# Layer-2 matmul split into fp32r high and low parts on two of every three steps, with the attention mixing divided between GpSimd and Vector

A Trainium2 kernel in raw Bass, reviewed for correctness before it was run.

## The reference

~~~python
import numpy as np
import jax
import jax.numpy as jnp
def _softmax(x, axis=-1):
    return jax.nn.softmax(x, axis=axis)
def _gelu(x):
    return jax.nn.gelu(x, approximate=True)
def _silu(x):
    return jax.nn.silu(x)
def _sigmoid(x):
    return jax.nn.sigmoid(x)
def _layernorm(x, axis=-1, eps=1e-05):
    m = jnp.mean(x, axis=axis, keepdims=True)
    v = jnp.var(x, axis=axis, keepdims=True)
    return (x - m) / jnp.sqrt(v + eps)
def _scatter_add(tgt, idx, src, axis=0):
    return tgt.at[idx].add(src)
def _segment_sum(src, seg, n):
    return jax.ops.segment_sum(src, seg, n)
kernel_name = 'mk_rec_standalone_d1_rec_r8_ede5ce'
def setup_inputs(seed: int=0):
    np.random.seed(seed)
    _w = jnp.asarray
    def _rec_inputs():
        import jax
        import jax.numpy as jnp
        _rk = jax.random.key(seed)
        r_mask = jax.random.randint(jax.random.fold_in(_rk, 1), (512, 200), 0, 2, jnp.int32)
        return r_mask
    r_mask = _rec_inputs()
    def _L0_rec_setup():
        import jax, jax.numpy as jnp
        import numpy as np
        B, S, D = (512, 200, 64)
        POS_DIM = 2
        H1, H2 = (80, 40)
        NEG_INF = -1000000000.0
        key = jax.random.key(seed)
        ks = jax.random.split(key, 12)
        scale = lambda fan_in: 1.0 / np.sqrt(fan_in)
        return {'sequence_emb': jax.random.normal(ks[0], (B, S, D), dtype=jnp.float32), 'target_emb': jax.random.normal(ks[1], (B, D), dtype=jnp.float32), 'mask': jax.random.randint(ks[2], (B, S), 0, 2, dtype=jnp.int32), 'pos_emb': jax.random.normal(ks[3], (S, POS_DIM), dtype=jnp.float32) * 0.02, 'proj_w': jax.random.normal(ks[4], (D + POS_DIM, D), dtype=jnp.float32) * scale(D + POS_DIM), 'proj_b': jnp.zeros((D,), dtype=jnp.float32), 'w1': jax.random.normal(ks[5], (4 * D, H1), dtype=jnp.float32) * scale(4 * D), 'b1': jnp.zeros((H1,), dtype=jnp.float32), 'w2': jax.random.normal(ks[6], (H1, H2), dtype=jnp.float32) * scale(H1), 'b2': jnp.zeros((H2,), dtype=jnp.float32), 'w3': jax.random.normal(ks[7], (H2, 1), dtype=jnp.float32) * scale(H2), 'b3': jnp.zeros((1,), dtype=jnp.float32)}
    _L0_rec_all = _L0_rec_setup()
    _L0_rec_in = {k: v for k, v in _L0_rec_all.items() if k in ('sequence_emb', 'target_emb', 'pos_emb', 'proj_w', 'proj_b', 'w1', 'b1', 'w2', 'b2', 'w3', 'b3')}
    del _L0_rec_all
    return {'r_mask': r_mask, 'L0_rec_sequence_emb': _L0_rec_in['sequence_emb'], 'L0_rec_target_emb': _L0_rec_in['target_emb'], 'L0_rec_pos_emb': _L0_rec_in['pos_emb'], 'L0_rec_proj_w': _L0_rec_in['proj_w'], 'L0_rec_proj_b': _L0_rec_in['proj_b'], 'L0_rec_w1': _L0_rec_in['w1'], 'L0_rec_b1': _L0_rec_in['b1'], 'L0_rec_w2': _L0_rec_in['w2'], 'L0_rec_b2': _L0_rec_in['b2'], 'L0_rec_w3': _L0_rec_in['w3'], 'L0_rec_b3': _L0_rec_in['b3']}
def reference(r_mask, L0_rec_sequence_emb, L0_rec_target_emb, L0_rec_pos_emb, L0_rec_proj_w, L0_rec_proj_b, L0_rec_w1, L0_rec_b1, L0_rec_w2, L0_rec_b2, L0_rec_w3, L0_rec_b3):
    import jax
    import jax.numpy as jnp
    def _L0_rec_ref(sequence_emb, target_emb, mask, pos_emb, proj_w, proj_b, w1, b1, w2, b2, w3, b3):
        import jax, jax.numpy as jnp
        import numpy as np
        B, S, D = (512, 200, 64)
        POS_DIM = 2
        H1, H2 = (80, 40)
        NEG_INF = -1000000000.0
        tgt = jnp.broadcast_to(target_emb[:, None, :], (B, S, D))
        pos = jnp.broadcast_to(pos_emb[None, :, :], (B, S, POS_DIM))
        tgt = jnp.concatenate([tgt, pos], axis=-1) @ proj_w + proj_b
        din = jnp.concatenate([tgt, sequence_emb, tgt - sequence_emb, tgt * sequence_emb], axis=-1)
        h = jax.nn.sigmoid(din @ w1 + b1)
        h = jax.nn.sigmoid(h @ w2 + b2)
        score = (h @ w3 + b3)[..., 0]
        score = jnp.where(mask == 0, jnp.float32(NEG_INF), score)
        attn = jax.nn.softmax(score, axis=-1)
        return jnp.einsum('bs,bsd->bd', attn, sequence_emb)
    y = _L0_rec_ref(L0_rec_sequence_emb, L0_rec_target_emb, r_mask, L0_rec_pos_emb, L0_rec_proj_w, L0_rec_proj_b, L0_rec_w1, L0_rec_b1, L0_rec_w2, L0_rec_b2, L0_rec_w3, L0_rec_b3)
    return y
_drawn_inputs = setup_inputs
def setup_inputs(seed=0):
    import zlib
    import numpy as np
    out = dict(_drawn_inputs(seed))
    spreads = {'L0_rec_proj_b': (0.0, 2.0), 'L0_rec_b1': (0.0, 2.0), 'L0_rec_b2': (0.0, 2.0)}
    factors = {'L0_rec_pos_emb': 64.0}
    for name, (base, spread) in spreads.items():
        noise = np.random.default_rng([zlib.crc32(name.encode()), seed]).standard_normal(out[name].shape)
        drawn = base * np.exp(spread * noise) if base else spread * noise
        out[name] = jnp.asarray(drawn.astype(out[name].dtype))
    for name, factor in factors.items():
        out[name] = (out[name] * factor).astype(out[name].dtype)
    return out
~~~

## The kernel before

This version passed the check below.

~~~python
import concourse.bass as bass
from concourse import mybir
from contextlib import ExitStack
def din_attention_program(nc, r_mask, seq, target, pos_emb, proj_w, proj_b, w1, b1, w2, b2, w3, b3, out):
    fp32 = mybir.dt.float32
    fp32r = mybir.dt.float32r
    i32 = mybir.dt.int32
    ALU = mybir.AluOpType
    ACT = mybir.ActivationFunctionType
    AX = mybir.AxisListType
    B, S, D = seq.shape
    H1, H2 = w2.shape
    POS = pos_emb.shape[1]
    P = 128
    Q = B // P
    BLK = 12
    TRI = 3
    K2 = BLK // TRI
    NBLK = -(-S // BLK)
    LASTN = S - (NBLK - 1) * BLK
    NTRI = -(-S // TRI)
    SPAD = NBLK * BLK
    NEG_INF = -1000000000.0
    LOWEST = -3.0e38
    BODY = 3 * BLK
    LOOP0 = 20
    TURNS = (S - LOOP0) // BODY
    LOOP1 = LOOP0 + TURNS * BODY
    END = S + 34
    SEQ_LAG, PROD_LAG, L1_LAG, ADD_LAG, HID_LAG, L2_LAG, H2_LAG, L3_LAG = 1, 2, 5, 6, 7, 8, 9, 11
    ROWS_LAG, TR_LAG, SOFT_LAG, EXP_LAG, MIX_LAG = 23, 24, 25, 27, 27
    SUM_LAG = (29, 30, 31, 31)
    MASK_SLOT = 14
    NX, NZ, NH, NG = 6, 3, 4, 2
    RING = 3
    seq_v = seq.rearrange("(p q) s d -> p q s d", q=Q)
    mask_v = r_mask.rearrange("(p q) s -> p q s", q=Q)
    tgt_v = target.rearrange("(p q) d -> p q d", q=Q)
    out_v = out.rearrange("(p q) d -> p q d", q=Q)
    ctx = ExitStack()
    with ctx:
        ctx.enter_context(nc.allow_non_contiguous_dma(reason="a few small vectors and the transposed position table"))
        def sb(name, shape, dt=fp32):
            return ctx.enter_context(nc.sbuf_tensor(name, shape, dt))
        def ps(name):
            return ctx.enter_context(nc.psum_tensor(name, [P, 512], fp32))
        def sem(name):
            return ctx.enter_context(nc.semaphore(name))
        seq_sb = [sb(f"seq_sb{r}", [P, Q, BLK, D]) for r in range(RING)]
        mask_i = sb("mask_i", [P, Q, S], i32)
        tgt_sb = sb("tgt_sb", [P, Q, D])
        pos_t = sb("pos_t", [POS, S])
        proj_t2 = sb("proj_t2", [D, 2, D])
        proj_p2 = sb("proj_p2", [POS, 2, D])
        proj_b2 = sb("proj_b2", [P, 1])
        w1_sb = sb("w1_sb", [P, 4, H1])
        w1a, w1b, w1c, w1d = (w1_sb[:, n, :] for n in range(4))
        b1_sb = sb("b1_sb", [H1, 1])
        w2_raw = sb("w2_raw", [H1, H2])
        b2_3 = sb("b2_3", [TRI * H2, 1])
        w3_raw = sb("w3_raw", [H2, 1])
        b3_sb = sb("b3_sb", [BLK, 1])
        ident = sb("ident", [P, P])
        ones = sb("ones", [P, BLK])
        w_add = sb("w_add", [P, 2, H1])
        w_tgt = sb("w_tgt", [P, H1])
        tgt_t = sb("tgt_t", [D, 512])
        T2 = sb("T2", [P, 512])
        P_t = sb("P_t", [D, S])
        w_mul = sb("w_mul", [P, SPAD])
        U = sb("U", [H1, 512])
        V = sb("V", [P, SPAD])
        w2h = sb("w2h", [H1, TRI, H2])
        w2s = sb("w2s", [P, TRI, TRI * H2])
        w3s = sb("w3s", [P, K2, BLK])
        w3p = sb("w3p", [P, K2, 2, BLK], fp32r)
        w3h = sb("w3h", [H2, 1])
        bias2 = sb("bias2", [TRI * H2, 1])
        bias3 = sb("bias3", [2 * BLK, 1])
        keep = sb("keep", [P, Q, S])
        sunk = sb("sunk", [P, Q, S])
        W = [sb(f"W{r}", [P, BLK, H1]) for r in range(RING)]
        Vb = [sb(f"Vb{r}", [P, BLK]) for r in range(RING)]
        X = [sb(f"X{r}", [P, 512]) for r in range(NX)]
        Z = [sb(f"Z{r}", [H1, 512]) for r in range(NZ)]
        Hid = [sb(f"Hid{r}", [P, 512]) for r in range(NH)]
        G = [sb(f"G{r}", [P, 512]) for r in range(NG)]
        Ghi = [sb(f"Ghi{r}", [P, 512], fp32r) for r in range(NG)]
        Glo = [sb(f"Glo{r}", [P, 512], fp32r) for r in range(NG)]
        rows = sb("rows", [P, 512])
        masked = sb("masked", [P, Q, BLK + 1])
        shifted = sb("shifted", [P, Q, BLK + 1])
        new_max = sb("new_max", [P, Q, 1])
        E = sb("E", [P, Q, BLK + 1])
        mix = sb("mix", [P, Q, BLK + 1, D + 1])
        acc = sb("acc", [P, Q, D + 1])
        inv = sb("inv", [P, Q, 1])
        result = sb("result", [P, Q, D])
        pT = [ps(f"pT{i}") for i in range(2)]
        pL1 = [ps(f"pL1{i}") for i in range(2)]
        pL2 = [ps(f"pL2{i}") for i in range(2)]
        pL3 = ps("pL3")
        pSc = ps("pSc")
        s_seq = [sem(f"seq_loaded{r}") for r in range(RING)]
        s_in = sem("inputs_loaded")
        s_small = sem("small_loaded")
        s_tiny = sem("small_loaded_by_gpsimd")
        s_mask = sem("mask_loaded")
        s_keep = sem("mask_factors")
        s_zero = sem("w3_cleared")
        s_set = sem("gpsimd_setup")
        s_pset = sem("tensor_setup")
        s_vset = sem("vector_setup")
        s_aset = sem("scalar_setup")
        s_tr = sem("pair_transposed")
        s_copy = sem("seq_copied")
        s_prod = sem("product_written")
        s_w3 = sem("w3_split")
        s_w = sem("weights_built")
        s_wstep = sem("weights_step")
        s_l1 = sem("layer1_done")
        s_add = sem("targets_added")
        s_hid = sem("hidden1_done")
        s_l2 = sem("layer2_done")
        s_g = sem("hidden2_done")
        s_glo = sem("hidden2_split")
        s_l3 = sem("layer3_done")
        s_rows = sem("rows_copied")
        s_sc = sem("scores_transposed")
        s_read = sem("scores_read")
        s_soft = sem("softmax_step")
        s_exp = sem("exp_done")
        s_mix = sem("mix_done")
        s_sum = sem("block_summed")
        s_fin = sem("final_step")
        s_out = sem("output_stored")
        SOFT = 5
        WSTEP = 2
        MIX = 2 + Q
        FROM_1 = {"scalar": (s_hid, s_exp), "tensor": (s_l1, s_sc), "gpsimd": (s_mix,), "vector": (s_read, s_sum)}
        def start_from_1(eng, name):
            for s in FROM_1[name]:
                eng.sem_inc(s, 1)
        def base(s):
            return 1 if any(s is x for group in FROM_1.values() for x in group) else 0
        def wait(eng, s, first, t, per_turn):
            if isinstance(t, int):
                if first > 0:
                    eng.wait_ge(s, base(s) + first)
            else:
                eng.wait_ge(s, t * per_turn + (base(s) + first))
        def run(eng, slot, first=0):
            for tau in range(first, LOOP0):
                slot(tau, 0)
            with eng.Fori(0, TURNS) as t:
                for tau in range(LOOP0, LOOP0 + BODY):
                    slot(tau, t)
            for tau in range(LOOP1, END):
                slot(tau, 0)
        def block_at(tau, lag):
            c, r = divmod(tau - lag, BLK)
            return c if r == 0 and 0 <= c < NBLK else None
        def steps_of(c):
            return LASTN if c == NBLK - 1 else BLK
        N_IN, N_SMALL, N_TINY = 2 + 4, 4, 2 * TRI + 2
        block = ctx.enter_context(nc.Block())
        @block.sync
        def _(sp):
            sp.dma_start(tgt_sb[:, :, :], tgt_v).then_inc(s_in, 16)
            sp.dma_start(proj_t2[:, :, :], proj_w[0:D, :].unsqueeze(1).to_broadcast([D, 2, D])).then_inc(s_in, 16)
            sp.dma_start(seq_sb[0][:, :, :, :], seq_v[:, :, 0:BLK, :]).then_inc(s_seq[0], 16)
            sp.wait_ge(s_small, 16 * N_SMALL)
            sp.wait_ge(s_tiny, 16 * N_TINY)
            sp.dma_start(mask_i[:, :, :], mask_v).then_inc(s_mask, 16)
            for c in range(1, RING):
                sp.dma_start(seq_sb[c][:, :, :, :], seq_v[:, :, c * BLK:(c + 1) * BLK, :]).then_inc(s_seq[c], 16)
            for c in range(RING, NBLK):
                wait(sp, s_mix, MIX * (c - RING + 1), 0, 0)
                n = steps_of(c)
                sp.dma_start(seq_sb[c % RING][:, :, 0:n, :], seq_v[:, :, c * BLK:c * BLK + n, :])\
                  .then_inc(s_seq[c % RING], 16)
            sp.wait_ge(s_fin, 2)
            sp.dma_start(out_v, result[:, :, :]).then_inc(s_out, 16)
            sp.wait_ge(s_out, 16)
        @block.scalar
        def _(act):
            start_from_1(act, "scalar")
            act.dma_start(proj_p2[:, :, :], proj_w[D:D + POS, :].unsqueeze(1).to_broadcast([POS, 2, D])).then_inc(s_in, 16)
            act.dma_start(pos_t[:, :], pos_emb.rearrange("s j -> j s")).then_inc(s_in, 16)
            for h in range(2):
                act.dma_start(w1_sb[h * D:(h + 1) * D, :, :], w1.rearrange("(n d) h -> d n h", d=D)).then_inc(s_in, 16)
            for h in range(2):
                act.dma_start(proj_b2[h * D:(h + 1) * D, :], proj_b.rearrange("(d a) -> d a", a=1))\
                   .then_inc(s_small, 16)
            act.dma_start(b1_sb[:, :], b1.rearrange("(h a) -> h a", a=1)).then_inc(s_small, 16)
            act.dma_start(w2_raw[:, :], w2).then_inc(s_small, 16)
            act.wait_ge(s_pset, 3)
            act.wait_ge(s_small, 16 * N_SMALL)
            nc.scalar.activation(T2[:, :], pL1[1][:, :], ACT.Identity, bias=proj_b2[:, 0:1]).then_inc(s_aset, 1)
            def slot(tau, t):
                g = tau - SEQ_LAG
                if 0 <= g < S:
                    h = g % 2 * D
                    if g % 2 == 0:
                        wait(act, s_tr, g // 2 + 1, t, BODY // 2)
                    wait(act, s_l1, g - NX + 1, t, BODY)
                    nc.scalar.activation(X[g % NX][h:h + D, :], pT[g // 2 % 2][h:h + D, :], ACT.Copy)\
                      .then_inc(s_copy, 1)
                g = tau - HID_LAG
                if 0 <= g < S:
                    wait(act, s_add, g + 1, t, BODY)
                    wait(act, s_l2, g - NH + 1, t, BODY)
                    if g % BLK == 0:
                        wait(act, s_w, g // BLK + 1, t, BODY // BLK)
                    nc.scalar.activation(Hid[g % NH][0:H1, :], Z[g % NZ][:, :], ACT.Tanh, scale=0.5,
                                         bias=Vb[g // BLK % RING][0:H1, g % BLK:g % BLK + 1]).then_inc(s_hid, 1)
                g = tau - H2_LAG
                if 0 <= g < S and (g % TRI == TRI - 1 or g == S - 1):
                    k = g // TRI
                    wait(act, s_l2, g + 1, t, BODY)
                    wait(act, s_l3, k - NG + 1, t, BODY // TRI)
                    for part in (G, Ghi):
                        nc.scalar.activation(part[k % NG][0:TRI * H2, :], pL2[k % 2][0:TRI * H2, :], ACT.Tanh,
                                             scale=0.5, bias=bias2[:, 0:1]).then_inc(s_g, 1)
                c = block_at(tau, ROWS_LAG)
                if c is not None:
                    wait(act, s_l3, min(K2 * (c + 1), NTRI), t, BODY // TRI)
                    wait(act, s_sc, c, t, BODY // BLK)
                    nc.scalar.activation(rows[0:2 * BLK, :], pL3[0:2 * BLK, :], ACT.Identity, bias=bias3[:, 0:1])\
                      .then_inc(s_rows, 1)
                c = block_at(tau, EXP_LAG)
                if c is not None:
                    wait(act, s_soft, SOFT * c + 4, t, SOFT * BODY // BLK)
                    wait(act, s_mix, MIX * c, t, MIX * BODY // BLK)
                    n = steps_of(c) + 1
                    nc.scalar.activation(E[:, :, 0:n], shifted[:, :, 0:n], ACT.Exp).then_inc(s_exp, 1)
            for tau in range(HID_LAG):
                slot(tau, 0)
            act.wait_ge(s_vset, 7)
            act.wait_ge(s_set, 3)
            run(act, slot, HID_LAG)
        @block.tensor
        def _(pe):
            start_from_1(pe, "tensor")
            pe.wait_ge(s_in, 16 * N_IN)
            pe.wait_ge(s_set, 2)
            for q in range(Q):
                last = nc.tensor.transpose(pL1[0][0:D, q * P:(q + 1) * P], tgt_sb[:, q, :], ident[:, :])
            last.then_inc(s_pset, 1)
            nc.tensor.matmul(pL2[0][:, 0:S], proj_p2[:, :, :].rearrange("k a m -> k (a m)"), pos_t[:, :],
                             start=True, stop=True).then_inc(s_pset, 1)
            pe.wait_ge(s_vset, 2)
            nc.tensor.matmul(pL1[1][:, :], proj_t2[:, :, :].rearrange("k a m -> k (a m)"), tgt_t[:, :],
                             start=True, stop=True).then_inc(s_pset, 1)
            pe.wait_ge(s_vset, 3)
            nc.tensor.matmul(pL2[1][0:H1, 0:S], w_tgt[0:D, :], P_t[:, :], start=True, stop=True).then_inc(s_pset, 1)
            pe.wait_ge(s_vset, 6)
            nc.tensor.matmul(pL3[0:TRI * H2, 0:1], w2h[:, :, :].rearrange("k a m -> k (a m)"), ones[0:H1, 0:1],
                             start=True, stop=True).then_inc(s_pset, 1)
            nc.tensor.matmul(pSc[0:BLK, 0:1], ones[0:H2, :], w3h[:, :], start=True, stop=True).then_inc(s_pset, 1)
            def slot(tau, t):
                if tau % 2 == 0 and tau < S:
                    p, c, i = tau // 2, tau // BLK, tau % BLK
                    if i == 0:
                        wait(pe, s_seq[c % RING], 16 * (c // RING + 1), t, 16)
                    wait(pe, s_copy, 2 * (p - 2) + 2, t, BODY)
                    for q in range(Q):
                        last = nc.tensor.transpose(
                            pT[p % 2][:, q * P:(q + 1) * P],
                            seq_sb[c % RING][:, q, i:i + 2, :].rearrange("p s d -> p (s d)"), ident[:, :])
                    last.then_inc(s_tr, 1)
                g = tau - L2_LAG
                if 0 <= g < S:
                    k, j = divmod(g, TRI)
                    wait(pe, s_hid, g + 1, t, BODY)
                    if j == 0:
                        wait(pe, s_g, 2 * (k - 1), t, 2 * BODY // TRI)
                    nc.tensor.matmul(pL2[k % 2][0:TRI * H2, :], w2s[:, j, :], Hid[g % NH][:, :], start=(j == 0),
                                     stop=(j == TRI - 1 or g == S - 1)).then_inc(s_l2, 1)
                g = tau - L1_LAG
                if 0 <= g < S:
                    if g % BLK == 0:
                        wait(pe, s_w, g // BLK + 1, t, BODY // BLK)
                    wait(pe, s_prod, g + 1, t, BODY)
                    wait(pe, s_add, g - 1, t, BODY)
                    nc.tensor.matmul(pL1[g % 2][0:H1, :], W[g // BLK % RING][:, g % BLK, :], X[g % NX][:, :],
                                     start=True, stop=True).then_inc(s_l1, 1)
                g = tau - L3_LAG
                if 0 <= g < S and (g % TRI == TRI - 1 or g == S - 1):
                    k = g // TRI
                    j = k % K2
                    wait(pe, s_glo, k + 1, t, BODY // TRI)
                    if j == 0:
                        wait(pe, s_rows, k // K2, t, BODY // BLK)
                    w = w3p[:, j, :, :].rearrange("k a m -> k (a m)")
                    nc.tensor.matmul(pL3[0:2 * BLK, :], w, Ghi[k % NG][:, :], start=(j == 0), stop=False)
                    nc.tensor.matmul(pL3[0:2 * BLK, :], w, Glo[k % NG][:, :], start=False,
                                     stop=(j == K2 - 1 or g == S - 1)).then_inc(s_l3, 1)
                c = block_at(tau, TR_LAG)
                if c is not None:
                    wait(pe, s_rows, c + 1, t, BODY // BLK)
                    wait(pe, s_read, c, t, BODY // BLK)
                    for q in range(Q):
                        last = nc.tensor.transpose(pSc[:, q * P:(q + 1) * P], rows[:, q * P:(q + 1) * P], ident[:, :])
                    last.then_inc(s_sc, 1)
            for tau in range(4):
                slot(tau, 0)
            pe.wait_ge(s_aset, 1)
            nc.tensor.matmul(pL1[0][0:H1, :], w_tgt[0:D, :], T2[0:D, :], start=True, stop=True).then_inc(s_pset, 1)
            pe.wait_ge(s_vset, 8)
            run(pe, slot, 4)
        @block.gpsimd
        def _(pool):
            start_from_1(pool, "gpsimd")
            nc.gpsimd.memset(w3s[:, :, :], 0.0).then_inc(s_zero, 1)
            nc.gpsimd.memset(ident[:, :], 0.0).then_inc(s_set, 1)
            nc.gpsimd.memset(ones[:, :], 1.0)
            pool.wait_ge(s_set, 1)
            nc.gpsimd.affine_select(out=ident[:, :], in_=ident[:, :], compare_op=ALU.not_equal, fill=1.0, base=0,
                                    pattern=[[-1, P]], channel_multiplier=1).then_inc(s_set, 1)
            pool.wait_ge(s_zero, 1)
            for g in range(TRI):
                pool.dma_start(w3s[g * H2:(g + 1) * H2, :, :].rearrange("h k c -> h (k c)")[:, g::BLK + TRI],
                               w3.to_broadcast([H2, K2])).then_inc(s_tiny, 16)
            pool.dma_start(w3_raw[:, :], w3).then_inc(s_tiny, 16)
            for g in range(TRI):
                pool.dma_start(b2_3[g * H2:(g + 1) * H2, :], b2.rearrange("(h a) -> h a", a=1)).then_inc(s_tiny, 16)
            pool.dma_start(b3_sb[:, :], b3.rearrange("(a b) -> a b", a=1).to_broadcast([BLK, 1])).then_inc(s_tiny, 16)
            nc.gpsimd.memset(acc[:, :, :], 0.0)
            nc.gpsimd.memset(rows[:, :], 0.0)
            for hid in Hid:
                nc.gpsimd.memset(hid[:, :], 0.0)
            for part in G:
                nc.gpsimd.memset(part[:, :], 0.0)
            for part in Ghi:
                last = nc.gpsimd.memset(part[:, :].bitcast(fp32), 0.0)
            last.then_inc(s_set, 1)
            def weights(c, t):
                r = c % RING
                s0 = c * BLK if isinstance(t, int) else t * BODY + c * BLK
                if c == 0:
                    pool.wait_ge(s_vset, 4)
                wait(pool, s_l1, BLK * (c - RING + 1), t, BODY)
                nc.gpsimd.tensor_tensor(W[r][:, :, :], w_mul[:, bass.ds(s0, BLK)].unsqueeze(2).to_broadcast([P, BLK, H1]),
                                        w1d[:, :].unsqueeze(1).to_broadcast([P, BLK, H1]), ALU.mult)\
                  .then_inc(s_wstep, 1)
                if c == 0:
                    pool.wait_ge(s_vset, 5)
                wait(pool, s_hid, BLK * (c - RING + 1), t, BODY)
                nc.gpsimd.tensor_copy(Vb[r][:, :], V[:, bass.ds(s0, BLK)]).then_inc(s_wstep, 1)
                wait(pool, s_wstep, WSTEP * (c + 1), t, WSTEP * BODY // BLK)
                pairs = W[r][:, :, :].rearrange("p (s e) h -> p s e h", e=2)
                nc.gpsimd.tensor_tensor(pairs, pairs, w_add[:, :, :].unsqueeze(1).to_broadcast([P, BLK // 2, 2, H1]),
                                        ALU.add).then_inc(s_w, 1)
            def mixing(c, t):
                n = steps_of(c)
                wait(pool, s_exp, c + 1, t, BODY // BLK)
                wait(pool, s_sum, Q * c, t, Q * BODY // BLK)
                nc.gpsimd.tensor_tensor(mix[:, :, 0, :], acc[:, :, :], E[:, :, 0:1].to_broadcast([P, Q, D + 1]),
                                        ALU.mult).then_inc(s_mix, 1)
                nc.gpsimd.tensor_copy(mix[:, :, 1:n + 1, D], E[:, :, 1:n + 1]).then_inc(s_mix, 1)
                for q in range(Q):
                    nc.gpsimd.tensor_tensor(mix[:, q, 1:n + 1, 0:D], seq_sb[c % RING][:, q, 0:n, :],
                                            E[:, q, 1:n + 1].unsqueeze(2).to_broadcast([P, n, D]), ALU.mult)\
                      .then_inc(s_mix, 1)
            weights(0, 0)
            weights(1, 0)
            def slot(tau, t):
                c = block_at(tau, -4)
                if c is not None and c >= 2:
                    weights(c, t)
                c = block_at(tau, MIX_LAG)
                if c is not None:
                    mixing(c, t)
            run(pool, slot)
        @block.vector
        def _(dve):
            start_from_1(dve, "vector")
            nc.vector.memset(w_add[:, :, :], 0.0)
            nc.vector.memset(w_mul[:, :], 1.0)
            nc.vector.memset(V[:, :], 0.0)
            nc.vector.memset(bias3[:, :], 0.0)
            nc.vector.memset(masked[:, :, 0:1], LOWEST)
            nc.vector.memset(w2s[:, :, :], 0.0).then_inc(s_vset, 1)
            dve.wait_ge(s_in, 16 * N_IN)
            nc.vector.tensor_tensor(w_tgt[:, :], w1a, w1c, ALU.add)
            dve.wait_ge(s_pset, 1)
            nc.vector.tensor_copy(tgt_t[:, :], pL1[0][0:D, :]).then_inc(s_vset, 1)
            dve.wait_ge(s_pset, 2)
            nc.vector.tensor_copy(P_t[:, :], pL2[0][0:D, 0:S]).then_inc(s_vset, 1)
            dve.wait_ge(s_vset, 1)
            for h in range(2):
                half = slice(h * D, (h + 1) * D)
                nc.vector.tensor_tensor(w_add[half, h, :], w1b[half, :], w1c[half, :], ALU.subtract)
                last = nc.vector.tensor_copy(w_mul[half, h:S:2], pL2[0][half, h:S:2])
            last.then_inc(s_vset, 1)
            dve.wait_ge(s_pset, 4)
            dve.wait_ge(s_small, 16 * N_SMALL)
            dve.wait_ge(s_tiny, 16 * N_TINY)
            nc.vector.tensor_scalar(V[0:H1, 0:S], pL2[1][0:H1, 0:S], b1_sb[:, 0:1], 0.5, ALU.add, ALU.mult)\
              .then_inc(s_vset, 1)
            nc.vector.tensor_scalar(w3h[:, :], w3_raw[:, :], 0.5, None, ALU.mult)
            nc.vector.tensor_scalar(w2h[:, :, :], w2_raw[:, :].unsqueeze(1).to_broadcast([H1, TRI, H2]), 0.5, None,
                                    ALU.mult).then_inc(s_vset, 1)
            for g in range(TRI):
                nc.vector.tensor_scalar(w2s[0:H1, g, g * H2:(g + 1) * H2], w2_raw[:, :], 0.5, None, ALU.mult)
            nc.vector.tensor_scalar(w3p[:, :, 0, :], w3s[:, :, :], 0.5, None, ALU.mult).then_inc(s_w3, 1)
            dve.wait_ge(s_w3, 1)
            nc.vector.scalar_tensor_tensor(out=w3p[:, :, 1, :], in0=w3s[:, :, :], scalar=0.5,
                                           in1=w3p[:, :, 0, :].bitcast(fp32), op0=ALU.mult, op1=ALU.subtract)
            dve.wait_ge(s_pset, 6)
            nc.vector.tensor_scalar(bias2[:, :], pL3[0:TRI * H2, 0:1], b2_3[:, 0:1], 0.5, ALU.add, ALU.mult)
            nc.vector.tensor_tensor(bias3[0:BLK, :], pSc[0:BLK, 0:1], b3_sb[:, :], ALU.add).then_inc(s_vset, 1)
            dve.wait_ge(s_pset, 7)
            nc.vector.tensor_copy(U[:, :], pL1[0][0:H1, :]).then_inc(s_vset, 1)
            dve.wait_ge(s_vset, 8)
            def mask_factors():
                dve.wait_ge(s_mask, 16)
                nc.vector.tensor_scalar(keep[:, :, :], mask_i[:, :, :], 0.0, None, ALU.not_equal).then_inc(s_keep, 1)
                dve.wait_ge(s_keep, 1)
                nc.vector.tensor_scalar(sunk[:, :, :], keep[:, :, :], 1.0, -NEG_INF, ALU.subtract, ALU.mult)\
                  .then_inc(s_keep, 1)
            def slot(tau, t):
                if tau == MASK_SLOT:
                    mask_factors()
                g = tau - PROD_LAG
                if 0 <= g < S:
                    h = g % 2 * D
                    wait(dve, s_copy, g + 1, t, BODY)
                    nc.vector.tensor_tensor(X[g % NX][D - h:P - h, :], X[g % NX][h:h + D, :], T2[h:h + D, :],
                                            ALU.mult).then_inc(s_prod, 1)
                g = tau - ADD_LAG
                if 0 <= g < S:
                    wait(dve, s_l1, g + 1, t, BODY)
                    wait(dve, s_hid, g - NZ + 1, t, BODY)
                    nc.vector.tensor_tensor(Z[g % NZ][:, :], pL1[g % 2][0:H1, :], U[:, :], ALU.add)\
                      .then_inc(s_add, 1)
                g = tau - H2_LAG - 1
                if 0 <= g < S and (g % TRI == TRI - 1 or g == S - 1):
                    k = g // TRI
                    wait(dve, s_g, 2 * k + 2, t, 2 * BODY // TRI)
                    wait(dve, s_l3, k - NG + 1, t, BODY // TRI)
                    nc.vector.tensor_tensor(Glo[k % NG][:, :], G[k % NG][:, :], Ghi[k % NG][:, :].bitcast(fp32),
                                            ALU.subtract).then_inc(s_glo, 1)
                c = block_at(tau, SOFT_LAG)
                if c is not None:
                    n = steps_of(c)
                    s0 = c * BLK if isinstance(t, int) else t * BODY + c * BLK
                    wait(dve, s_sc, c + 1, t, BODY // BLK)
                    nc.vector.tensor_reduce(masked[:, :, 1:n + 1], pSc[:, :].rearrange("p (q s) -> p q s", q=Q)
                                            [:, :, 0:2 * BLK].rearrange("p q (a s) -> p q s a", a=2)[:, :, 0:n, :],
                                            AX.X, ALU.add).then_inc(s_read, 1)
                    wait(dve, s_read, c + 1, t, BODY // BLK)
                    nc.vector.tensor_tensor(masked[:, :, 1:n + 1], masked[:, :, 1:n + 1], keep[:, :, bass.ds(s0, n)],
                                            ALU.mult).then_inc(s_soft, 1)
                    wait(dve, s_soft, SOFT * c + 1, t, SOFT * BODY // BLK)
                    nc.vector.tensor_tensor(masked[:, :, 1:n + 1], masked[:, :, 1:n + 1], sunk[:, :, bass.ds(s0, n)],
                                            ALU.add).then_inc(s_soft, 1)
                c = block_at(tau, SOFT_LAG)
                if c is not None:
                    wait(dve, s_soft, SOFT * c + 2, t, SOFT * BODY // BLK)
                    n = steps_of(c) + 1
                    nc.vector.tensor_reduce(new_max[:, :, :], masked[:, :, 0:n], AX.X, ALU.max).then_inc(s_soft, 1)
                c = block_at(tau, SOFT_LAG + 1)
                if c is not None:
                    wait(dve, s_soft, SOFT * c + 3, t, SOFT * BODY // BLK)
                    wait(dve, s_exp, c, t, BODY // BLK)
                    n = steps_of(c) + 1
                    nc.vector.tensor_tensor(shifted[:, :, 0:n], masked[:, :, 0:n],
                                            new_max[:, :, :].to_broadcast([P, Q, n]), ALU.subtract)\
                      .then_inc(s_soft, 1)
                    wait(dve, s_soft, SOFT * c + 4, t, SOFT * BODY // BLK)
                    nc.vector.tensor_copy(masked[:, :, 0:1], new_max[:, :, :]).then_inc(s_soft, 1)
                for q in range(Q):
                    c = block_at(tau, SUM_LAG[q])
                    if c is not None:
                        wait(dve, s_mix, MIX * c + MIX - Q + q + 1, t, MIX * BODY // BLK)
                        n = steps_of(c) + 1
                        nc.vector.tensor_reduce(acc[:, q, :], mix[:, q, 0:n, :].rearrange("p s d -> p d s"), AX.X,
                                                ALU.add).then_inc(s_sum, 1)
            run(dve, slot)
            wait(dve, s_sum, Q * NBLK, 0, 0)
            nc.vector.reciprocal(inv[:, :, :], acc[:, :, D:D + 1]).then_inc(s_fin, 1)
            dve.wait_ge(s_fin, 1)
            nc.vector.tensor_tensor(result[:, :, :], acc[:, :, 0:D], inv[:, :, :].to_broadcast([P, Q, D]), ALU.mult)\
              .then_inc(s_fin, 1)
_INS = ['r_mask', 'L0_rec_sequence_emb', 'L0_rec_target_emb', 'L0_rec_pos_emb', 'L0_rec_proj_w', 'L0_rec_proj_b',
        'L0_rec_w1', 'L0_rec_b1', 'L0_rec_w2', 'L0_rec_b2', 'L0_rec_w3', 'L0_rec_b3']
def kernel(**inputs):
    import numpy as _np
    import concourse.bacc as _bacc
    from concourse import mybir as _mybir
    from concourse.bass_utils import run_bass_kernel_spmd as _run
    nc = _bacc.Bacc("TRN2", target_bir_lowering=False, num_devices=1)
    arrays, args = {}, []
    for name in _INS:
        a = _np.ascontiguousarray(inputs[name])
        arrays[f"in_{name}"] = a
        args.append(nc.dram_tensor(f"in_{name}", a.shape, _mybir.dt.from_np(a.dtype), kind="ExternalInput").ap())
    b, _, d = inputs['L0_rec_sequence_emb'].shape
    out = nc.dram_tensor("out_dram", (b, d), _mybir.dt.float32, kind="ExternalOutput").ap()
    din_attention_program(nc, *args, out)
    r = _run(nc, [arrays], core_ids=[0])
    return r.results[0]["out_dram"]
~~~

## The change

For steps whose index modulo three is in `SPLIT`, the fp32 layer-2 matmul becomes three fp32r matmuls: high weights by high activations, low weights by high activations, and high weights by low activations. ScalarE writes the activation twice, as `Hid` and as the rounded `Hhi`. GpSimd forms `Hlo` as their difference, one step before the matmul needs it. To make room on GpSimd, the carried accumulator term, the weight column and the last query group of the weighted sum move to VectorE under a new semaphore `s_vmix`. Later stages up to and including the mixing shift by one step or more.

~~~diff
--- before.py
+++ after.py
@@ -26,11 +26,15 @@
     LOOP0 = 20
     TURNS = (S - LOOP0) // BODY
     LOOP1 = LOOP0 + TURNS * BODY
     END = S + 34
-    SEQ_LAG, PROD_LAG, L1_LAG, ADD_LAG, HID_LAG, L2_LAG, H2_LAG, L3_LAG = 1, 2, 5, 6, 7, 8, 9, 11
-    ROWS_LAG, TR_LAG, SOFT_LAG, EXP_LAG, MIX_LAG = 23, 24, 25, 27, 27
-    SUM_LAG = (29, 30, 31, 31)
+    SEQ_LAG, PROD_LAG, L1_LAG, ADD_LAG, HID_LAG, LO_LAG, L2_LAG, H2_LAG, L3_LAG = 1, 2, 5, 6, 7, 8, 9, 10, 12
+    ROWS_LAG, TR_LAG, SOFT_LAG, EXP_LAG = 24, 25, 26, 28
+    MIX_LAG = (28, 29, 30)
+    VMIX_LAG = 29
+    SUM_LAG = (30, 31, 31, 30)
+    SPLIT = (1, 2)
+    NSPLIT = len(SPLIT)
     MASK_SLOT = 14
     NX, NZ, NH, NG = 6, 3, 4, 2
     RING = 3
     seq_v = seq.rearrange("(p q) s d -> p q s d", q=Q)
@@ -71,8 +75,9 @@
         U = sb("U", [H1, 512])
         V = sb("V", [P, SPAD])
         w2h = sb("w2h", [H1, TRI, H2])
         w2s = sb("w2s", [P, TRI, TRI * H2])
+        w2p = sb("w2p", [P, TRI, 2, TRI * H2], fp32r)
         w3s = sb("w3s", [P, K2, BLK])
         w3p = sb("w3p", [P, K2, 2, BLK], fp32r)
         w3h = sb("w3h", [H2, 1])
         bias2 = sb("bias2", [TRI * H2, 1])
@@ -83,8 +88,10 @@
         Vb = [sb(f"Vb{r}", [P, BLK]) for r in range(RING)]
         X = [sb(f"X{r}", [P, 512]) for r in range(NX)]
         Z = [sb(f"Z{r}", [H1, 512]) for r in range(NZ)]
         Hid = [sb(f"Hid{r}", [P, 512]) for r in range(NH)]
+        Hhi = [sb(f"Hhi{r}", [P, 512], fp32r) for r in range(NH)]
+        Hlo = [sb(f"Hlo{r}", [P, 512], fp32r) for r in range(NH)]
         G = [sb(f"G{r}", [P, 512]) for r in range(NG)]
         Ghi = [sb(f"Ghi{r}", [P, 512], fp32r) for r in range(NG)]
         Glo = [sb(f"Glo{r}", [P, 512], fp32r) for r in range(NG)]
         rows = sb("rows", [P, 512])
@@ -114,14 +121,15 @@
         s_aset = sem("scalar_setup")
         s_tr = sem("pair_transposed")
         s_copy = sem("seq_copied")
         s_prod = sem("product_written")
-        s_w3 = sem("w3_split")
+        s_wp = sem("split_step")
         s_w = sem("weights_built")
         s_wstep = sem("weights_step")
         s_l1 = sem("layer1_done")
         s_add = sem("targets_added")
         s_hid = sem("hidden1_done")
+        s_lo = sem("hidden1_split")
         s_l2 = sem("layer2_done")
         s_g = sem("hidden2_done")
         s_glo = sem("hidden2_split")
         s_l3 = sem("layer3_done")
@@ -130,15 +138,17 @@
         s_read = sem("scores_read")
         s_soft = sem("softmax_step")
         s_exp = sem("exp_done")
         s_mix = sem("mix_done")
+        s_vmix = sem("mix_done_by_vector")
         s_sum = sem("block_summed")
         s_fin = sem("final_step")
         s_out = sem("output_stored")
         SOFT = 5
         WSTEP = 2
-        MIX = 2 + Q
-        FROM_1 = {"scalar": (s_hid, s_exp), "tensor": (s_l1, s_sc), "gpsimd": (s_mix,), "vector": (s_read, s_sum)}
+        MIX = len(MIX_LAG)
+        VMIX = 2 + Q - MIX
+        FROM_1 = {"scalar": (s_hid, s_exp), "tensor": (s_l1, s_sc), "gpsimd": (s_mix,), "vector": (s_read, s_sum, s_vmix)}
         def start_from_1(eng, name):
             for s in FROM_1[name]:
                 eng.sem_inc(s, 1)
         def base(s):
@@ -175,8 +185,9 @@
             for c in range(1, RING):
                 sp.dma_start(seq_sb[c][:, :, :, :], seq_v[:, :, c * BLK:(c + 1) * BLK, :]).then_inc(s_seq[c], 16)
             for c in range(RING, NBLK):
                 wait(sp, s_mix, MIX * (c - RING + 1), 0, 0)
+                wait(sp, s_vmix, VMIX * (c - RING + 1), 0, 0)
                 n = steps_of(c)
                 sp.dma_start(seq_sb[c % RING][:, :, 0:n, :], seq_v[:, :, c * BLK:c * BLK + n, :])\
                   .then_inc(s_seq[c % RING], 16)
             sp.wait_ge(s_fin, 2)
@@ -211,10 +222,12 @@
                     wait(act, s_add, g + 1, t, BODY)
                     wait(act, s_l2, g - NH + 1, t, BODY)
                     if g % BLK == 0:
                         wait(act, s_w, g // BLK + 1, t, BODY // BLK)
-                    nc.scalar.activation(Hid[g % NH][0:H1, :], Z[g % NZ][:, :], ACT.Tanh, scale=0.5,
-                                         bias=Vb[g // BLK % RING][0:H1, g % BLK:g % BLK + 1]).then_inc(s_hid, 1)
+                    for part in (Hid, Hhi) if g % TRI in SPLIT else (Hid,):
+                        last = nc.scalar.activation(part[g % NH][0:H1, :], Z[g % NZ][:, :], ACT.Tanh, scale=0.5,
+                                                    bias=Vb[g // BLK % RING][0:H1, g % BLK:g % BLK + 1])
+                    last.then_inc(s_hid, 1)
                 g = tau - H2_LAG
                 if 0 <= g < S and (g % TRI == TRI - 1 or g == S - 1):
                     k = g // TRI
                     wait(act, s_l2, g + 1, t, BODY)
@@ -231,8 +244,9 @@
                 c = block_at(tau, EXP_LAG)
                 if c is not None:
                     wait(act, s_soft, SOFT * c + 4, t, SOFT * BODY // BLK)
                     wait(act, s_mix, MIX * c, t, MIX * BODY // BLK)
+                    wait(act, s_vmix, VMIX * c, t, VMIX * BODY // BLK)
                     n = steps_of(c) + 1
                     nc.scalar.activation(E[:, :, 0:n], shifted[:, :, 0:n], ACT.Exp).then_inc(s_exp, 1)
             for tau in range(HID_LAG):
                 slot(tau, 0)
@@ -271,13 +285,21 @@
                     last.then_inc(s_tr, 1)
                 g = tau - L2_LAG
                 if 0 <= g < S:
                     k, j = divmod(g, TRI)
-                    wait(pe, s_hid, g + 1, t, BODY)
+                    if j in SPLIT:
+                        wait(pe, s_lo, k * NSPLIT + SPLIT.index(j) + 1, t, NSPLIT * BODY // TRI)
+                    else:
+                        wait(pe, s_hid, g + 1, t, BODY)
                     if j == 0:
                         wait(pe, s_g, 2 * (k - 1), t, 2 * BODY // TRI)
-                    nc.tensor.matmul(pL2[k % 2][0:TRI * H2, :], w2s[:, j, :], Hid[g % NH][:, :], start=(j == 0),
-                                     stop=(j == TRI - 1 or g == S - 1)).then_inc(s_l2, 1)
+                    parts = [(w2s[:, j, :], Hid)] if j not in SPLIT else \
+                        [(w2p[:, j, 0, :], Hhi), (w2p[:, j, 1, :], Hhi), (w2p[:, j, 0, :], Hlo)]
+                    for n, (w, hid) in enumerate(parts):
+                        last = nc.tensor.matmul(pL2[k % 2][0:TRI * H2, :], w, hid[g % NH][:, :],
+                                                start=(j == 0 and n == 0),
+                                                stop=((j == TRI - 1 or g == S - 1) and n == len(parts) - 1))
+                    last.then_inc(s_l2, 1)
                 g = tau - L1_LAG
                 if 0 <= g < S:
                     if g % BLK == 0:
                         wait(pe, s_w, g // BLK + 1, t, BODY // BLK)
@@ -331,9 +353,9 @@
             for hid in Hid:
                 nc.gpsimd.memset(hid[:, :], 0.0)
             for part in G:
                 nc.gpsimd.memset(part[:, :], 0.0)
-            for part in Ghi:
+            for part in Ghi + Hhi:
                 last = nc.gpsimd.memset(part[:, :].bitcast(fp32), 0.0)
             last.then_inc(s_set, 1)
             def weights(c, t):
                 r = c % RING
@@ -351,28 +373,29 @@
                 wait(pool, s_wstep, WSTEP * (c + 1), t, WSTEP * BODY // BLK)
                 pairs = W[r][:, :, :].rearrange("p (s e) h -> p s e h", e=2)
                 nc.gpsimd.tensor_tensor(pairs, pairs, w_add[:, :, :].unsqueeze(1).to_broadcast([P, BLK // 2, 2, H1]),
                                         ALU.add).then_inc(s_w, 1)
-            def mixing(c, t):
-                n = steps_of(c)
-                wait(pool, s_exp, c + 1, t, BODY // BLK)
-                wait(pool, s_sum, Q * c, t, Q * BODY // BLK)
-                nc.gpsimd.tensor_tensor(mix[:, :, 0, :], acc[:, :, :], E[:, :, 0:1].to_broadcast([P, Q, D + 1]),
-                                        ALU.mult).then_inc(s_mix, 1)
-                nc.gpsimd.tensor_copy(mix[:, :, 1:n + 1, D], E[:, :, 1:n + 1]).then_inc(s_mix, 1)
-                for q in range(Q):
-                    nc.gpsimd.tensor_tensor(mix[:, q, 1:n + 1, 0:D], seq_sb[c % RING][:, q, 0:n, :],
-                                            E[:, q, 1:n + 1].unsqueeze(2).to_broadcast([P, n, D]), ALU.mult)\
-                      .then_inc(s_mix, 1)
             weights(0, 0)
             weights(1, 0)
             def slot(tau, t):
+                g = tau - LO_LAG
+                if 0 <= g < S and g % TRI in SPLIT:
+                    wait(pool, s_hid, g + 1, t, BODY)
+                    wait(pool, s_l2, g - NH + 1, t, BODY)
+                    nc.gpsimd.tensor_tensor(Hlo[g % NH][:, :], Hid[g % NH][:, :], Hhi[g % NH][:, :].bitcast(fp32),
+                                            ALU.subtract).then_inc(s_lo, 1)
                 c = block_at(tau, -4)
                 if c is not None and c >= 2:
                     weights(c, t)
-                c = block_at(tau, MIX_LAG)
-                if c is not None:
-                    mixing(c, t)
+                for q in range(MIX):
+                    c = block_at(tau, MIX_LAG[q])
+                    if c is not None:
+                        n = steps_of(c)
+                        wait(pool, s_exp, c + 1, t, BODY // BLK)
+                        wait(pool, s_sum, Q * c, t, Q * BODY // BLK)
+                        nc.gpsimd.tensor_tensor(mix[:, q, 1:n + 1, 0:D], seq_sb[c % RING][:, q, 0:n, :],
+                                                E[:, q, 1:n + 1].unsqueeze(2).to_broadcast([P, n, D]), ALU.mult)\
+                          .then_inc(s_mix, 1)
             run(pool, slot)
         @block.vector
         def _(dve):
             start_from_1(dve, "vector")
@@ -402,11 +425,15 @@
             nc.vector.tensor_scalar(w3h[:, :], w3_raw[:, :], 0.5, None, ALU.mult)
             nc.vector.tensor_scalar(w2h[:, :, :], w2_raw[:, :].unsqueeze(1).to_broadcast([H1, TRI, H2]), 0.5, None,
                                     ALU.mult).then_inc(s_vset, 1)
             for g in range(TRI):
-                nc.vector.tensor_scalar(w2s[0:H1, g, g * H2:(g + 1) * H2], w2_raw[:, :], 0.5, None, ALU.mult)
-            nc.vector.tensor_scalar(w3p[:, :, 0, :], w3s[:, :, :], 0.5, None, ALU.mult).then_inc(s_w3, 1)
-            dve.wait_ge(s_w3, 1)
+                last = nc.vector.tensor_scalar(w2s[0:H1, g, g * H2:(g + 1) * H2], w2_raw[:, :], 0.5, None, ALU.mult)
+            last.then_inc(s_wp, 1)
+            dve.wait_ge(s_wp, 1)
+            nc.vector.tensor_copy(w2p[:, :, 0, :], w2s[:, :, :]).then_inc(s_wp, 1)
+            nc.vector.tensor_scalar(w3p[:, :, 0, :], w3s[:, :, :], 0.5, None, ALU.mult).then_inc(s_wp, 1)
+            dve.wait_ge(s_wp, 3)
+            nc.vector.tensor_tensor(w2p[:, :, 1, :], w2s[:, :, :], w2p[:, :, 0, :].bitcast(fp32), ALU.subtract)
             nc.vector.scalar_tensor_tensor(out=w3p[:, :, 1, :], in0=w3s[:, :, :], scalar=0.5,
                                            in1=w3p[:, :, 0, :].bitcast(fp32), op0=ALU.mult, op1=ALU.subtract)
             dve.wait_ge(s_pset, 6)
             nc.vector.tensor_scalar(bias2[:, :], pL3[0:TRI * H2, 0:1], b2_3[:, 0:1], 0.5, ALU.add, ALU.mult)
@@ -470,13 +497,27 @@
                                             new_max[:, :, :].to_broadcast([P, Q, n]), ALU.subtract)\
                       .then_inc(s_soft, 1)
                     wait(dve, s_soft, SOFT * c + 4, t, SOFT * BODY // BLK)
                     nc.vector.tensor_copy(masked[:, :, 0:1], new_max[:, :, :]).then_inc(s_soft, 1)
+                c = block_at(tau, VMIX_LAG)
+                if c is not None:
+                    n = steps_of(c)
+                    wait(dve, s_exp, c + 1, t, BODY // BLK)
+                    wait(dve, s_sum, Q * c, t, Q * BODY // BLK)
+                    nc.vector.tensor_tensor(mix[:, :, 0, :], acc[:, :, :], E[:, :, 0:1].to_broadcast([P, Q, D + 1]),
+                                            ALU.mult).then_inc(s_vmix, 1)
+                    nc.vector.tensor_copy(mix[:, :, 1:n + 1, D], E[:, :, 1:n + 1]).then_inc(s_vmix, 1)
+                    for q in range(MIX, Q):
+                        nc.vector.tensor_tensor(mix[:, q, 1:n + 1, 0:D], seq_sb[c % RING][:, q, 0:n, :],
+                                                E[:, q, 1:n + 1].unsqueeze(2).to_broadcast([P, n, D]), ALU.mult)\
+                          .then_inc(s_vmix, 1)
                 for q in range(Q):
                     c = block_at(tau, SUM_LAG[q])
                     if c is not None:
-                        wait(dve, s_mix, MIX * c + MIX - Q + q + 1, t, MIX * BODY // BLK)
                         n = steps_of(c) + 1
+                        wait(dve, s_vmix, VMIX * (c + 1), t, VMIX * BODY // BLK)
+                        if q < MIX:
+                            wait(dve, s_mix, MIX * c + q + 1, t, MIX * BODY // BLK)
                         nc.vector.tensor_reduce(acc[:, q, :], mix[:, q, 0:n, :].rearrange("p s d -> p d s"), AX.X,
                                                 ALU.add).then_inc(s_sum, 1)
             run(dve, slot)
             wait(dve, s_sum, Q * NBLK, 0, 0)
~~~

## The check

The check is the build for the chip, then a run in the instruction-level simulator with its race detector on. The run must end, and the outputs must be finite and agree with the reference within bounds. The ways it can end:

A. it passes
B. a data race: two accesses to the same memory (SBUF, PSUM or DRAM) that nothing orders, a PSUM bank conflict among them
C. a semaphore race: a wait that different increments can meet, or an increment or clear that is not ordered with a wait and can change what the wait sees
D. deadlock or hang: instructions wait on each other for ever, whether the build finds the cycle, the simulator stops, or the run times out
E. NaN or inf turns up in an output or on the way
F. wrong values: finite, but they differ from the reference by more than the check allows
G. a read of memory that was never written or still holds another tile's data, or an access out of bounds
H. the build refuses the kernel: no space, an operand or instruction that the hardware rules do not allow, or a check of the builder such as low-precision accumulation
I. the chip stops the program with an error

## The review, before the run

**Loop form.** `LOOP0`=20, `BODY`=36 and `TURNS`=5, so the steady loop covers tau 20 to 199. A block event with lag L would be lost in the first trip if tau−L = −12 fell inside the loop, which needs L ≥ 32. The largest new lag is 31. The last event is block 16's sum at tau 223, below `END`=234. The short block (c=16, 8 steps) runs its exp, mixing and sums only after the loop, so `steps_of` is right.

**Counts.**
- `s_lo`: 24 increments per trip, and the wait uses `NSPLIT * BODY // TRI` = 24. Step 199 has k=66, j=1, so it waits for 133; 66·2+1 increments exist.
- `s_mix` and `s_vmix`: three per block, nine per trip. Both start from 1, so the first in-loop `VMIX * c` wait with c=0 becomes a wait for 1.
- `s_wp`: incremented and waited on by VectorE only. The wait for 3 covers both high parts.
- `s_set` still reaches 3, now on the last `Hhi` memset. `s_vset` still reaches 8, after `w2p` is complete.

**Hid, Hhi, Hlo (ring of 4).**
- ScalarE writes `Hid` then `Hhi`, with `last.then_inc(s_hid, 1)` on the second. The engine is FIFO, and the kernel already relies on a last-instruction increment elsewhere.
- GpSimd waits `s_hid` g+1, then `s_l2` g−3, before writing `Hlo`.
- PE waits `s_lo`, which follows `s_hid`, so its `Hhi` read is ordered transitively.
- Reuse by ScalarE waits `s_l2` g−3. That matmul had waited for the GpSimd read of the same slot.
- Partitions 80–127 are zeroed in `Hid` and `Hhi`. `Hlo` is written on all 128, so nothing unwritten is read.

**pL2.** Only the j=0 matmul has `start`. Step 199 stops on its third part. `s_l2` rises on the last of the three matmuls. Reuse waits `s_g` 2(k−1), so the ScalarE read of triple k−2 is over. The eight PSUM banks are unchanged.

**mix, E, acc, seq_sb.**
- Both writers of `mix` wait `s_sum` 4c. Each sum waits `s_vmix` 3(c+1), and for q<3 also `s_mix` 3c+q+1, which matches the order in which GpSimd issues q.
- Exp waits both mixing semaphores before overwriting `E`. The sync reload of `seq_sb` waits both as well.
- VectorE now reads `acc`, which GpSimd cleared. That is ordered by `s_set` 3, then ScalarE, then `s_exp`.

**Deadlock.** Per step: Hid at g+7, Lo at g+8, L2 at g+9, H2 at g+10, Glo at g+11, L3 at g+12. Rows are at 12c+24, after the last L3 at 12c+23. Exp is at 12c+28. The first GpSimd mix shares that tau, but exp depends only on earlier taus. VectorE mixing is at 29 and sums are at 30 and 31, after mix q at 28+q. No wait points forward.

**Space and numerics.** `Hhi`, `Hlo` and `w2p` add about 19 KiB, for roughly 150 KiB per partition. The Trainium skill's SBUF page gives about 208 KiB usable. Only the low-by-low product is dropped, which is tiny. Mixed fp32 and fp32r matmuls accumulate into fp32 PSUM.

**Least trusted place.** While GpSimd writes `mix[:, q, 1:n + 1, 0:D]`, VectorE writes `mix[:, :, 0, :]` and `mix[:, :, 1:n + 1, D]` with no order between them. The elements are disjoint: row 0 and column 64 against rows 1–12, columns 0–63. Only a detector that compares bounding ranges would object. A smaller doubt is GpSimd producing an fp32r output, which the earlier version did only on ScalarE and VectorE.

Chances: A 80%, B 7%, C 1%, D 2%, E 1%, F 3%, G 1%, H 5%, I 0%.

Forecast: A

## The result

The version passed the check.

## Which parts matter

Each of these was run through the same check:

- the change without its part at lines 235 to 335 (from `n = steps_of(c) + 1`) of the kernel before: read memory that it had not written, or went out of bounds ("RuntimeError: Attempt to read data for sbuf tensor Hhi1 (id: 61) accessed memory that's partially uninitialized")

## Why

The version passes. One partial run exists, and it decides one place: the clearing of `Hhi`. The other points rest on reading the code.

**Padding partitions of the split.** ScalarE writes only `part[g % NH][0:H1, :]`, which is partitions 0–79. The GpSimd subtraction and the PE matmuls read all 128. `for part in Ghi + Hhi:` clears the rest. The `s_set` increment sits on the last memset, and ScalarE waits `act.wait_ge(s_set, 3)` before its first hidden step. The partial run took this clearing back, together with the PE split and the exp wait on `s_vmix`. It stopped on `Hhi1`. With the PE lines gone, the only reader of `Hhi` left is GpSimd's `Hlo` subtraction. The first split step is g=1 and 1 % 4 = 1, which fits the name. `Hlo` needs no clearing because it is written on every partition. The low product is also exact there: the padding rows of `w2s` are zero, so both halves of `w2p` are zero.

**Two activations, one increment.** `last.then_inc(s_hid, 1)` sits on the second write. One count therefore covers `Hid`, `Hhi`, both reads of `Z` and both reads of `Vb`. Had the increment stayed on the first, GpSimd could read `Hhi` early and VectorE could overwrite `Z` under the second read (not run).

**Ring reuse.** ScalarE's wait on `s_l2` for g−3 covers slot g % 4. The PE raises `s_l2` after the third product. On split steps it waits `s_lo` first, so GpSimd's read of that slot is also over. `s_lo` rises twice per triple, 24 per trip, and the wait uses `NSPLIT * BODY // TRI` = 24. A rate of 36, as for plain per-step semaphores, would make the waits of the second trip ask for more than is raised by then, and hang (not run).

**Accumulation in `pL2`.** `start=(j == 0 and n == 0)` is true once per triple. The PSUM page of the Trainium skill says a matmul with the first flag clears the written bits of its bank and quadrants. A `start` on every step's first part would make the next result overwrite the partial sum (not run).

**Mixing on two engines.** Each block raises `s_mix` three times and `s_vmix` three times, nine per trip each. Both start from 1, so the waits with c=0 inside the loop are met.
- Exp waits for both before it overwrites `E`, and the reload of `seq_sb` waits for both.
- Each sum waits `VMIX * (c + 1)`, and for q below 3 also `MIX * c + q + 1`.
- The first of these also protects `acc`: every sum follows the VectorE multiply that reads the whole of it.

In query groups 0 to 2 of `mix`, GpSimd writes rows 1 to n and columns 0 to 63 while VectorE writes row 0 and column 64; VectorE alone writes group 3. The elements are disjoint, and the pass shows that the race detector raised no objection.

**Loop shape.** The largest lag is 31. With lag 32 the body's first slot, tau 20, would give c=−1, and `block_at` would emit nothing. Block 2, due at that slot in the second trip, would then be lost.

**Not settled.** The partial run changed three things and stopped at the first fault. It says nothing about whether the exp wait on `s_vmix` is needed, nor how close the values are with the PE split alone. No run shows the error margin or the speed.

## On a chip

How the chip rounds a GpSimd, VectorE or ScalarE write to fp32r, and so how much the low parts recover, is shown by nothing here. The VectorE page of the Trainium skill warns that dense completion increments from several engines can deadlock on trn2; this kernel raises a semaphore on most of its steps, and the simulator pass does not speak to that.

## The review in hindsight

The forecast was right. The deciding work was tying each new buffer to a count: one `s_hid` increment after both activations, `s_lo` at 24 per trip, and `s_mix` and `s_vmix` at nine per trip with a base of 1. The line "Partitions 80–127 are zeroed in `Hid` and `Hhi`" includes the one thing the partial run shows to be needed, the clearing of `Hhi`; the clearing of `Hid` was not taken back.

There is one small error in the loop argument. It says an event with lag 32 or more "would be lost in the first trip". In the first trip nothing is due at tau−L = −12. The loss falls on the later trips, where the same slot stands for blocks 2, 5, 8 and 11. The limit of 32 and the conclusion are unaffected.

The doubt about a detector that compares bounding ranges on `mix`, and the doubt about GpSimd producing an fp32r output, were stated as doubts and weighted low. The passing run answers both for this check.

## What to carry to other kernels

When a change adds a second copy of a buffer whose producer fills only some partitions, look at the widest reader and make sure the rest is cleared, as the failed partial run shows for `Hhi`. A reader added on another engine counts as much as the matmul for which the copy was made. In an accumulation group that gains more matmuls, check that only the very first carries the start flag, since the PSUM page says that flag clears the written bits of the whole bank in its quadrants.
